# A change to a kernel

A Trainium2 kernel in raw Bass. Each change is traced through the code before it is run; then its result is given, and at the end why.

## The inputs

From the reference program:

~~~python
kernel_name = 'mk_perceiver_d2_seqx_r8_b15bf7'
~~~

The reference program's inputs, by name, type and shape:

~~~text
x: float32 [1, 64, 128]
ctx_1024: float32 [1, 6272, 128]
L0_xattn_Wq: float32 [128, 128]
L0_xattn_bq: float32 [128]
L0_xattn_Wk: float32 [128, 128]
L0_xattn_bk: float32 [128]
L0_xattn_Wv: float32 [128, 128]
L0_xattn_bv: float32 [128]
L0_xattn_Wo: float32 [128, 128]
L0_xattn_bo: float32 [128]
L0_attn_Wq: float32 [16, 64, 128]
L0_attn_bq: float32 [16, 64]
L0_attn_Wk: float32 [16, 64, 128]
L0_attn_bk: float32 [16, 64]
L0_attn_Wv: float32 [16, 64, 128]
L0_attn_bv: float32 [16, 64]
L0_attn_proj: float32 [1024, 128]
L0_ffn_router_w: float32 [128, 8]
L0_ffn_w1: float32 [8, 128, 128]
L0_ffn_w2: float32 [8, 128, 128]
L0_ffn_shared_gate_up: float32 [128, 256]
L0_ffn_shared_down: float32 [128, 128]
L0_ffn_shared_gate_w: float32 [128, 1]
L1_xattn_Wq: float32 [128, 128]
L1_xattn_bq: float32 [128]
L1_xattn_Wk: float32 [128, 128]
L1_xattn_bk: float32 [128]
L1_xattn_Wv: float32 [128, 128]
L1_xattn_bv: float32 [128]
L1_xattn_Wp: float32 [128, 128]
L1_xattn_bp: float32 [128]
L1_xattn_q_gamma: float32 [8]
L1_xattn_q_beta: float32 [8]
L1_xattn_k_gamma: float32 [8]
L1_xattn_k_beta: float32 [8]
L1_attn_qkv_w: float32 [384, 128]
L1_attn_qkv_b: float32 [384]
L1_attn_proj_w: float32 [128, 128]
L1_attn_proj_b: float32 [128]
L1_ffn_gate_w: float32 [128, 32]
L1_ffn_shared_gate_w: float32 [128, 256]
L1_ffn_shared_up_w: float32 [128, 256]
L1_ffn_shared_down_w: float32 [256, 128]
L1_ffn_routed_gate_w: float32 [32, 128, 256]
L1_ffn_routed_up_w: float32 [32, 128, 256]
L1_ffn_routed_down_w: float32 [32, 256, 128]
~~~

## The kernel

This version passes the check below. Parts that the changes do not touch are left out, as marked.

~~~python
from contextlib import ExitStack
import numpy as np
import concourse.bass as bass
from concourse import mybir
F32 = mybir.dt.float32
F32R = mybir.dt.float32r
U32 = mybir.dt.uint32
ALU = mybir.AluOpType
ACT = mybir.ActivationFunctionType
AX = mybir.AxisListType.X
P = 128
T = 64
D = 128
S = 6272
H = 16
DH = D // H
NG = 4
HG = H // NG
GC = HG * DH
GQ = HG * T
NT = S // P
BT = 4
NB = -(-NT // BT)
CW = BT * P
AUG = DH + 1
SH = 16
SD = 64
NP_ = SH // 2
E0, E1 = 8, 32
F0, F1 = 128, 256
EW = 3 * F1
EPS = 1e-5
XSCALE = DH ** -0.5
QROWS = 3 * GC
COPIES = P // GC
KC = [(0, 2), (2, 4), (4, 7), (7, 10), (10, NB)]
CTX_PIECES = [0, 512, 1536, 3072, 4608, S]
KEYS_AHEAD = 6
WARM = 4
KEY_COPIES = (0, 1, 0)
SHIFT_ROWS = (3, 7)
HALF = P // 2
STEPS_OF_GROUP = [[0]] + [[b, b + 1] for b in range(1, NB, 2)]
PROBS = 3
MAX_BANKS = (4, 5, 7)
ACC = 6
def pair_bank(k):
    return 4 + 2 * (k % 2)
def slot_list():
    out = [("shift", 0, 0)]
    for g in range(1, NG):
        out.append(("max", g, 0))
        if g > 1:
            out.append(("shift", g - 1, 0))
        out += [("max", g, k) for k in range(1, NB)]
    return out + [("shift", NG - 1, 0)]
SLOTS = slot_list()
EARLY_SLOTS = 2
def slots_of_steps():
    out, at = [], EARLY_SLOTS
    for n in range(NG * len(STEPS_OF_GROUP)):
        front, back = (0, 2) if n == 0 else (1, 1)
        out.append(([s for s in range(at, at + front) if s < len(SLOTS)],
                    [s for s in range(at + front, at + front + back) if s < len(SLOTS)]))
        at += front + back
    return out
STEP_SLOTS = slots_of_steps()
def uses(slots):
    return sum(2 if slot[0] == "max" else 1 for slot in slots)
MADE_OF_LAYER = NB + len(SLOTS)
READS_OF_LAYER = NB + uses(SLOTS)
def bank(s, p=0):
    return MAX_BANKS[(uses(SLOTS[:s]) + p) % 3]
def made(l, s):
    return l * MADE_OF_LAYER + NB + s
def reads_before(l, s):
    return l * READS_OF_LAYER + NB + uses(SLOTS[:s])
def score_bank(B):
    g, i = B // NB % NG, B % NB
    first = B - i
    return (2 * (first % 2), 2 - 2 * (first % 2), 4)[i % 3] if g + 1 == NG else 2 * (B % 2)
def score_user(B):
    return max((b for b in range(B - B % (NG * NB), B) if score_bank(b) == score_bank(B)), default=None)
STEPS = 2 * (NB + 1)
PE_KEYS = {"drain": 1, "o": 3, "x1": 6, "yT1": 7, "scores": 10, "probs": 11, "z": 12, "proj": 15, "ln2": 17, "y": 19,
           "yT3": 20, "q1": 21, "n1": 23}
PE_KEYS_IN_MAXIMA = {1: 24, 2: 25, 3: 26, 5: STEPS}
ACT_KEYS = {"drain": 3, "scores": 7, "vs": 12, "tab": 13, "sig": 17, "ln3": 19, "var": 20}
DVE_KEYS = {"ln1": 1, "qk": 2, "turned": 3, "z": 4, "h": 5, "hT": 6, "q1": 7, "n1": 8}
DVE_KEYS_IN_MAXIMA = {0: 9, 2: 10, 4: 11, 5: 12, 6: NB}
VALUE_BANKS = (5, 6, 3, 3, 1, 0, 1, 0, 1, 0, 1, 3, 2)
VALUES_IN_MAXIMA = {1: (2,), 3: (3,), 5: (4, 5), 6: (6,), 7: (7,), 8: (8,), 9: (9,), 12: (10,)}
ONE_VAR_BANK = 10
def var_bank(c):
    return 2 if c >= ONE_VAR_BANK else 2 + c % 2
def var_user(c):
    return max((b for b in range(c) if var_bank(b) == var_bank(c)), default=None)
def v_schedule(c):
    done = [0, 0, 1, 1, 2, 2] + [2 + min(6, -(-2 * n // 3)) + max(0, 3 * (n - 8) // 4) for n in range(NB)] + [NB - LAST_V]
    at = c + KEYS_AHEAD
    return range(done[at - 1] if at else 0, done[at] if c + 1 < NB else NB - LAST_V)
LAST_V = 2
def v_bank(l, c):
    return VALUE_BANKS[c] if l else 2 + c % 2
def v_user(l, c):
    return max((b for b in range(c) if v_bank(l, b) == v_bank(l, c)), default=None)
def width(c):
    return min(CW, S - c * CW)
def tiles(i):
    return min(BT, NT - i * BT)
HE_CHUNKS = [(0, 2), (2, 8), (8, 16), (16, 24), (24, E1)]
FIRST = [("wk0", P, D), ("bk0", P, 1)]
EARLY = [("wv0", P, D), ("wq0x3", P, NG * QROWS), ("bq0x3", QROWS, NG), ("wo0", P, D)]
LATE = [("wqa", P, SH * SD), ("wka", P, SH * SD), ("wva", P, SH * SD), ("proja", P, NP_ * D),
        ("bqa", P, NP_), ("bka", P, NP_), ("bva", P, SH),
        ("w1", P, (E0 + 2) * F0), ("w2", P, E0 * D), ("sdown0", P, D), ("router0", P, E0 + 1)]
CONST = [("ident", P, P), ("avg", P, P), ("sel", P, 2 * AUG), ("headmask", P, H), ("causal", P, T), ("iota", P, E1), ("cos", T, DH), ("sin", T, DH),
         ("qgb", QROWS, 2), ("kgb", P, 2), ("x", T, D)]
ROWS = [("bv0", T, D), ("bo0", T, D), ("bv1", T, D), ("bp1", T, D), ("bproj1", T, D), ("bqkv1", T, 3 * D)]
SMALL1 = [("wv1", P, D), ("wp1", P, D), ("wproj1", P, D), ("gate1", P, E1)]
RAW1 = [("wk1", P, D), ("wq1", P, D), ("cen", P, P), ("cen3", P, NG * QROWS), ("bk1", P, 1), ("bq1x3", QROWS, NG)]
TAIL1 = [("wqkv1", P, 3 * D), ("sgu1", P, 2 * F1), ("sdown1", P, 2 * D)]
PACKS = {"first": FIRST, "early": EARLY, "late": LATE, "const": CONST, "rows": ROWS, "small1": SMALL1, "raw1": RAW1, "tail1": TAIL1}
def words(pack):
    return sum(w for _, _, w in PACKS[pack])
NEAR = (3 * S - words("tail1")) // EW
assert (E1 - NEAR) * EW <= words("first") + words("early") + words("late")
def perceiver(nc, ctxT, packs, experts, out):
    with ExitStack() as ctx:
        def sb(name, shape, dt=F32):
            return ctx.enter_context(nc.sbuf_tensor(name, shape, dt))
        def sem(name):
            return ctx.enter_context(nc.semaphore(name))
        ps = ctx.enter_context(nc.psum_tensor("ps", [P, 8, 512], F32))
        arena = sb("arena", [P, 3 * S])
        ctx_sb, khi, klo = arena[:, 0:S], arena[:, S:2 * S], arena[:, 2 * S:3 * S]
        kst = sb("kst", [P, 2, S], F32R)
        qst = sb("qst", [P, NG, GQ], F32R)
        vaug = sb("vaug", [P, NT, H, AUG])
        prob = sb("prob", [P, PROBS, BT * GQ])
        w0 = sb("w0", [P, words("first") + words("early") + words("late")])
        consts = sb("consts", [P, words("const")])
        rows = sb("rows", [T, words("rows")])
        small1 = sb("small1", [P, words("small1")])
        wk1c = sb("wk1c", [P, D])
        wq1c = sb("wq1c", [P, D])
        qgb1 = sb("qgb1", [P, 2])
        spread = sb("spread", [P, P + COPIES - 1], F32R)
        qhl = sb("qhl", [P, 2 * T], F32R)
        bk1c = sb("bk1c", [P, 1])
        bk1g = sb("bk1g", [P, 1])
        bq1c = sb("bq1c", [P, 1])
        y = sb("y", [T, D])
        yT2 = sb("yT2", [P, 2 * T])
        attT = sb("attT", [P, T])
        avsb = sb("avsb", [P, GQ])
        eps_col = sb("eps_col", [P, 1])
# ... lines 158 to 187 left out
        SL = (E0 + 2) // 2
        QROW = GQ + 2 * T
# ... lines 190 to 196 left out
        def query_block(h):
            r = slice(h * GC, (h + 1) * GC)
            return qst[r, :, h * T:(h + 1) * T], ps[r, 4:8, QROW:QROW + T]
        def expert(e):
            return arena[:, e * EW:(e + 1) * EW] if e < NEAR else w0[:, (e - NEAR) * EW:(e - NEAR + 1) * EW]
# ... lines 202 to 209 left out
        k_split = sem("k_split")
        k_sq = sem("k_sq")
        k_var = sem("k_var")
        k_rstd = sem("k_rstd")
# ... lines 214 to 235 left out
        def nth(tag):
            return int(tag[2:]) + 1
        def ev(name):
            if name not in once:
                once[name] = sem(name)
            return once[name]
        block = ctx.enter_context(nc.Block())
        @block.sync
        def _(sp):
            def load(pack):
                t, at = base[pack]
                rmax = max(r for _, r, _ in PACKS[pack])
                sp.dma_start(t[0:rmax, at:at + words(pack)], packs[pack][0:rmax, :]).then_inc(in_pack[pack], 16)
            def stack(l, g, k):
                G = NG * l + g
                b0, b1 = KC[k]
                a, b = b0 * CW, min(b1 * CW, S)
                sp.wait_ge(k_split, l * NB + min(b1, NB))
                if G >= 2:
                    sp.wait_ge(scores_done, NB * (G - 2) + b1)
                else:
                    sp.wait_ge(ones_set, G + 1)
                for c, low in enumerate(KEY_COPIES):
                    sp.dma_start(kst[c:P:COPIES, G % 2, a:b].bitcast(F32),
                                 (klo if low else khi)[g * GC:(g + 1) * GC, a:b]).then_inc(in_stack[G % 2][k], 16)
            def load_experts(i, e0, e1):
                t, at = (arena, e0 * EW) if e0 < NEAR else (w0, (e0 - NEAR) * EW)
                sp.dma_start(t[:, at:at + (e1 - e0) * EW], experts[:, e0 * EW:e1 * EW]).then_inc(in_exp[i], 16)
            def ctx_piece(i):
                a, b = CTX_PIECES[i], CTX_PIECES[i + 1]
                sp.dma_start(ctx_sb[:, a:b], ctxT[:, a:b]).then_inc(in_ctx[i], 16)
# ... lines 267 to 282 left out
                    stack(0, g, k)
            sp.wait_ge(ev("l1_weights"), 1)
            load("late")
            for k in range(len(KC) + 1):
                if k < len(KC):
                    stack(1, 0, k)
                if k >= 1:
                    stack(1, 1, k - 1)
            sp.wait_ge(ev("ffn0_y"), 1)
            load_experts(1, NEAR, E1)
            sp.wait_ge(v_set, 2 * NB)
            first = S // EW
            load_experts(0, 0, first)
            for g in (2, 3):
                for k in range(len(KC)):
                    stack(1, g, k)
            for s in range(2):
                for k in range(len(KC)):
                    sp.wait_ge(in_stack[s][k], 48 * 4)
            load("tail1")
            load_experts(2, first, NEAR)
            sp.wait_ge(ev("out_ready"), 1)
            sp.dma_start(out, x).then_inc(out_stored, 16)
            sp.wait_ge(out_stored, 16)
        @block.gpsimd
        def _(pool):
            cols = kst[:, 0, :].bitcast(F32)
            nc.gpsimd.memset(cols[:, 0:2 * S // 3], 1.0)
            pool.wait_ge(ln_y, 1)
            nc.gpsimd.memset(cols[:, 2 * S // 3:S], 1.0).then_inc(ones_set, 1)
            pool.wait_ge(ones_set, 1)
            nc.gpsimd.memset(vaug[:, :, :, DH], 1.0).then_inc(v_ones, 1)
            pool.wait_ge(v_ones, 1)
            pool.wait_ge(q_ready, 2)
            nc.gpsimd.memset(kst[:, 1, :].bitcast(F32), 1.0).then_inc(ones_set, 1)
            pool.wait_ge(ones_set, 2)
            pool.wait_ge(av_done, NG * NB)
            for p in range(2):
                nc.gpsimd.memset(qst[p * HALF:p * HALF + GC, :, p * P + T:(p + 1) * P].bitcast(F32),
                                 0.0).then_inc(ev("shift_zero"), 1)
                pool.wait_ge(ev("shift_zero"), p + 1)
            for c in range(NB):
                a, b = c * CW, c * CW + width(c)
                pool.wait_ge(k_rstd, c + 1)
                nc.gpsimd.tensor_tensor(klo[:, a:b], klo[:, a:b], khi[:, a:b], ALU.mult).then_inc(k_scaled, 1)
        @block.scalar
        def _(act):
            n = [0]
            def link(ins):
                n[0] += 1
                ins.then_inc(act_step, 1)
                act.wait_ge(act_step, n[0])
            act.dma_start(consts[:, :], packs["const"]).then_inc(in_pack["const"], 16)
            nc.scalar.preload_act_table_set("natural_log_exp_and_others")
            def v_out(l, c):
                k = tiles(c)
                act.wait_ge(v_proj, l * NB + c + 1)
                nc.scalar.activation(vaug[:, BT * c:BT * c + k, :, 0:DH],
                                     ps[:, v_bank(l, c), 0:k * D].rearrange("p (t h d) -> p t h d", t=k, h=H),
                                     ACT.Copy).then_inc(v_set, 1)
            def keys0(c):
                a, b = c * CW, c * CW + width(c)
                act.wait_ge(k_proj, c + 1)
                nc.scalar.activation(khi[:, a:b].bitcast(F32R), ps[:, c % 2, 0:width(c)], ACT.Identity,
                                     bias=view["bk0"]).then_inc(k_full, 1)
            key_step = [0]
            def keys_until(n):
                for step in range(key_step[0], n):
                    c = step // 2
                    if step % 2 == 0 and 1 <= c < NB:
                        a, b = c * CW, c * CW + width(c)
                        act.wait_ge(k_proj, NB + c)
                        nc.scalar.activation(klo[:, a:b], ps[:, c % 2, 0:width(c)], ACT.Identity, bias=bk1g[:, 0:1],
                                             scale=view["kgb"][:, 0:1])
                        nc.scalar.activation(khi[:, a:b], ps[:, c % 2, 0:width(c)], ACT.Square,
                                             bias=bk1c[:, 0:1]).then_inc(k_sq, 1)
                    if step % 2 and c >= 1:
                        a, b = (c - 1) * CW, (c - 1) * CW + width(c - 1)
                        act.wait_ge(k_var, c)
                        link(nc.scalar.activation(khi[:, a:b], ps[:, var_bank(c - 1), 0:b - a], ACT.Ln, bias=eps_col[:, 0:1]))
                        nc.scalar.activation(khi[:, a:b], khi[:, a:b], ACT.Exp, scale=-0.5).then_inc(k_rstd, 1)
                    key_step[0] = step + 1
            def exps(l):
                for g in range(NG):
                    for i in range(NB):
                        G = NG * l + g
                        B = G * NB + i
                        if B >= PROBS:
                            act.wait_ge(av_done, B - PROBS + 1)
                        act.wait_ge(scores_done, B + 1)
                        b0, w = score_bank(B), tiles(i) * P
                        nc.scalar.activation(prob[:, B % PROBS, :].rearrange("p (u c) -> p u c", u=2)[:, :, 0:w],
                                             ps[:, b0:b0 + 2, 0:w], ACT.Exp, scale=XSCALE).then_inc(exp_done, 1)
                        if g >= 1 and i == 0:
                            act.wait_ge(av_done, NB * G)
                            if G >= 2:
                                act.wait_ge(o_ready, G - 1)
                            nc.scalar.activation(avsb[:, :], ps[:, ACC, 0:GQ], ACT.Copy).then_inc(acc_copied, 1)
                        if g == 0 and i == 0:
                            for v in range(NB - LAST_V, NB):
                                v_out(l, v)
            def stack_queries(l):
                act.wait_ge(ev(f"q{l}_rows"), 1)
                for h in range(HG // 2, HG):
                    last = nc.scalar.activation(*query_block(h), ACT.Copy)
                last.then_inc(q_ready, 1)
            def norm_std(tag):
                act.wait_ge(ln_var, nth(tag))
                link(nc.scalar.activation(lnv[:, 0:1], mv[:, 1:2], ACT.Ln, bias=eps_col[0:T, 0:1]))
                nc.scalar.activation(rstd[:, 0:1], lnv[:, 0:1], ACT.Exp, scale=-0.5).then_inc(ln_std, 1)
            act.wait_ge(ev("eps_set"), 1)
            norm_std("ln0")
            act.wait_ge(in_pack["first"], 16)
            for c in range(-KEYS_AHEAD, NB):
                if c + KEYS_AHEAD < NB:
                    keys0(c + KEYS_AHEAD)
                if c == 1 - KEYS_AHEAD:
                    stack_queries(0)
                for v in v_schedule(c):
                    v_out(0, v)
            exps(0)
            act.wait_ge(ev("l1_weights"), 1)
            for s in range(2):
                for k in range(len(KC)):
                    act.wait_ge(in_stack[s][k], 48 * 2)
            keys_until(ACT_KEYS["drain"])
            norm_std("ln1")
            keys_until(ACT_KEYS["scores"])
            act.wait_ge(ev("sa0_shifted"), 1)
            nc.scalar.activation(sa_s[:], sa_s[:], ACT.Exp, scale=SD ** -0.5).then_inc(ev("sa0_exp"), 1)
            act.wait_ge(ev("sa0_v"), 1)
            nc.scalar.activation(sa_v[:, 0:NP_ * SD], ps[:, 4, :], ACT.Copy).then_inc(ev("sa0_vs"), 1)
            keys_until(ACT_KEYS["vs"])
            norm_std("ln2")
            nc.scalar.preload_act_table_set("exp_and_others")
            keys_until(ACT_KEYS["tab"])
            act.wait_ge(ev("ffn0_negmax"), 1)
            nc.scalar.activation(stat[:, 0:E0], ps[:, 6, 0:E0], ACT.Exp, bias=stat[:, 8:9], accum_out=stat[:, 9:10])
            nc.scalar.activation(stat[:, 10:11], ps[:, 6, E0:E0 + 1], ACT.Tanh, scale=0.5).then_inc(ev("ffn0_exp"), 1)
            act.wait_ge(ev("ffn0_hidden"), 1)
            nc.scalar.activation(f0_sig[:], ps[:, 4:6, :].rearrange("p a b -> p (a b)")[:, 0:SL * F0],
                                 ACT.Tanh, scale=0.5).then_inc(ev("ffn0_sig"), 1)
            nc.scalar.preload_act_table_set("natural_log_exp_and_others")
            keys_until(ACT_KEYS["sig"])
            v_out(1, 0)
            norm_std("ln3")
            keys_until(ACT_KEYS["ln3"])
            act.wait_ge(ev("q1_ps"), 1)
            nc.scalar.activation(q_n[:, 0:T], ps[:, 4, GQ:GQ + T], ACT.Square, bias=bq1c[:, 0:1]).then_inc(ev("q1_sq"), 1)
            keys_until(ACT_KEYS["var"])
            act.wait_ge(ev("q1_var"), 1)
            link(nc.scalar.activation(q_n[:, T:2 * T], ps[:, 4, GQ + T:GQ + 2 * T], ACT.Ln, bias=eps_col[:, 0:1]))
            nc.scalar.activation(q_n[:, T:2 * T], q_n[:, T:2 * T], ACT.Exp, scale=-0.5).then_inc(ev("q1_std"), 1)
# ... lines 436 to 446 left out
            for u in range(2):
                half = sa_s[:, u * 4 * T:(u + 1) * 4 * T]
                act.wait_ge(ev("sa1_shifted"), u + 1)
                nc.scalar.activation(half, half, ACT.Exp, scale=DH ** -0.5).then_inc(ev("sa1_exp"), 1)
            act.wait_ge(ev("sa1_pT"), 2)
            nc.scalar.activation(sa_pT[0:T, 512:1024], ps[0:T, 4, :], ACT.Copy).then_inc(ev("sa1_pTs1"), 1)
            norm_std("ln5")
            nc.scalar.preload_act_table_set("exp_and_others")
            act.wait_ge(ev("top1"), 1)
            nc.scalar.activation(stat[0:T, 8:9], stat[0:T, 0:1], ACT.Tanh, scale=0.5).then_inc(ev("top1_tanh"), 1)
            act.wait_ge(ev("ffn1_shared"), 1)
            nc.scalar.activation(f1_sig[:, 1, :], ps[0:T, 5, 0:F1], ACT.Tanh, scale=0.5).then_inc(ev("shared_tanh"), 1)
            act.wait_ge(ev("top1_score"), 1)
            act.wait_ge(ev("ffn1_gu"), 1)
            nc.scalar.activation(f1_sig[:, 0, :], ps[0:T, 4, 0:F1], ACT.Tanh, scale=stat[0:T, 11:12]).then_inc(ev("ffn1_sig"), 1)
        @block.vector
        def _(dve):
            n = [0]
            def link(ins):
                n[0] += 1
                ins.then_inc(dve_step, 1)
                dve.wait_ge(dve_step, n[0])
            V = nc.vector
            def norm(tag, copies=1):
                link(V.bn_stats(st6[:, :], x))
                V.bn_aggr(mv[:, :], st6[:, :]).then_inc(ln_var, 1)
                dve.wait_ge(ln_var, nth(tag))
                dve.wait_ge(ln_std, nth(tag))
                V.tensor_scalar(y[:, :], x, mv[:, 0:1], rstd[:, 0:1], ALU.subtract, ALU.mult).then_inc(ln_y, 1)
                dve.wait_ge(ln_ps, nth(tag))
                V.tensor_copy(yT2[:, 0:copies * T].rearrange("p (c t) -> p c t", t=T),
                              ps[:, 7, 0:T].unsqueeze(1).to_broadcast([P, copies, T])).then_inc(ln_yT, 1)
            def stack_queries():
                for h in range(HG // 2):
                    last = V.tensor_copy(*query_block(h))
                last.then_inc(q_ready, 1)
            def max_pair(l, k):
                dve.wait_ge(max_made, l * MADE_OF_LAYER + k + 1)
                V.tensor_reduce(mx[:, :, k], ps[:, pair_bank(k):pair_bank(k) + 2, 0:width(k)], AX, ALU.max).then_inc(max_read, 1)
# ... lines 486 to 495 left out
                    r, c = slice(p * HALF, p * HALF + GC), slice(p * P, (p + 1) * P)
                    V.tensor_tensor(qst[r, g, c], qst[r, g, c].bitcast(F32), ps[r, bank(s), 0:P],
                                    ALU.subtract).then_inc(shift_ready, 1)
                dve.wait_ge(shift_ready, 2 * (NG * l + g + 1))
                dve.sem_inc(max_read, 1)
            def shift(reads):
                dve.wait_ge(max_read, reads)
                link(V.tensor_reduce(mtop[:, :], mx[:, :, :], AX, ALU.max))
                hi, lo = (mhl[:, :, r] for r in SHIFT_ROWS)
                link(V.tensor_copy(hi.bitcast(F32R), mtop[:, :]))
                V.tensor_tensor(lo.bitcast(F32R), mtop[:, :], hi, ALU.subtract).then_inc(shift_cols, 1)
            def copy_acc(G):
                dve.wait_ge(av_done, NB * (G + 1))
                dve.wait_ge(o_ready, G)
                V.tensor_copy(avsb[:, :], ps[:, ACC, 0:GQ]).then_inc(acc_copied, 1)
            key_step = [0]
            def keys_until(n):
                for c in range(key_step[0], min(n, NB)):
                    a, b = c * CW, c * CW + width(c)
                    dve.wait_ge(k_scaled, c + 1)
                    V.tensor_scalar(khi[:, a:b].bitcast(F32R), klo[:, a:b], view["kgb"][:, 1:2], None,
                                    ALU.add).then_inc(k_full, 1)
                    dve.wait_ge(k_full, NB + c + 1)
                    V.scalar_tensor_tensor(klo[:, a:b], klo[:, a:b], view["kgb"][:, 1:2], khi[:, a:b],
                                           ALU.add, ALU.subtract).then_inc(k_split, 1)
                    key_step[0] = c + 1
            def split(c):
                a, b = c * CW, c * CW + width(c)
                dve.wait_ge(k_full, c + 1)
                V.scalar_tensor_tensor(klo[:, a:b], ps[:, c % 2, 0:width(c)], view["bk0"], khi[:, a:b],
                                       ALU.add, ALU.subtract).then_inc(k_split, 1)
            def cross(l):
                G0 = NG * l
                for k in range(NB):
                    if l == 0 and k + KEYS_AHEAD < NB:
                        split(k + KEYS_AHEAD)
                    if l == 1:
                        keys_until(DVE_KEYS_IN_MAXIMA.get(k, 0))
                    max_pair(l, k)
                shift(reads_before(l, 0))
                for s in range(EARLY_SLOTS):
                    max_slot(l, s)
                for n, (front, back) in enumerate(STEP_SLOTS):
                    g, j = divmod(n, len(STEPS_OF_GROUP))
                    for s in front + back:
                        max_slot(l, s)
                    if l == 1 and g == NG - 1 and j == 1:
                        dve.wait_ge(ev("bias1_T"), 1)
                        V.tensor_copy(attT[:, :], ps[:, 7, 0:T]).then_inc(ev("bias1_Ts"), 1)
                        link(V.tensor_tensor(x, x, view["bp1"], ALU.add))
                        dve.wait_ge(ev("bias1_out"), 1)
                        link(V.tensor_tensor(x, ps[0:T, 7, D:2 * D], x, ALU.add))
                    if l == 0 and g == NG - 1 and j == 1:
                        dve.wait_ge(ev("l1_ps"), 1)
                        V.tensor_copy(wk1c[:, :], ps[:, 7, 0:D])
                        V.tensor_copy(bk1c[:, :], ps[:, 7, D:D + 1])
                        V.tensor_tensor(bk1g[:, :], ps[:, 7, D:D + 1], view["kgb"][:, 0:1], ALU.mult)
                        V.tensor_copy(bq1c[:, :], ps[:, 7, D + 1:D + 2])
                        V.tensor_copy(qgb1[0:QROWS, :], view["qgb"])
                        V.tensor_copy(qgb1[QROWS:P, :], ps[QROWS:P, 7, D + 2:D + 4]).then_inc(ev("l1_wk"), 1)
                        V.tensor_copy(wq1c[:, :], ps[:, 7, D + 4:2 * D + 4]).then_inc(ev("l1_weights"), 1)
                    if l == 0 and g == NG - 1 and j == 4:
                        for s in range(2):
                            for k in range(len(KC)):
                                dve.wait_ge(in_stack[s][k], 48 * 2)
                        dve.wait_ge(ev("l1_weights"), 1)
                        dve.wait_ge(ev("k1_first"), 1)
                        V.tensor_scalar(klo[:, 0:CW], ps[:, 7, 0:CW], bk1c[:, 0:1], view["kgb"][:, 0:1], ALU.add, ALU.mult)
                        link(V.tensor_scalar(khi[:, 0:CW], ps[:, 7, 0:CW], bk1c[:, 0:1], None, ALU.add))
                        V.tensor_tensor(khi[:, 0:CW], khi[:, 0:CW], khi[:, 0:CW], ALU.mult).then_inc(k_sq, 1)
                copy_acc(G0 + NG - 1)
            def cross_out(l, tag, bv=None, bo=None):
                dve.wait_ge(o_ready, NG * (l + 1))
                o = ps[:, ACC, GQ:GQ + H * AUG].rearrange("p (j a) -> p j a", a=2 * AUG)
                link(V.reciprocal(stat[:, 0:8], o[:, :, DH]))
                y4 = y[:, :].rearrange("p (j u a) -> p j u a", u=2, a=DH)
                for u in range(2):
                    r = slice(64 * u, 64 * u + 64)
                    att_ins = V.tensor_tensor(y4[:, :, u, :], o[r, :, u * AUG:u * AUG + DH],
                                              stat[r, 0:8].unsqueeze(2).to_broadcast([T, 8, DH]), ALU.mult)
                if bv is not None:
                    link(att_ins)
                    V.tensor_tensor(y[:, :], y[:, :], bv, ALU.add).then_inc(ev(f"{tag}_att"), 1)
                    link(V.tensor_tensor(x, x, bo, ALU.add))
                else:
                    att_ins.then_inc(ev(f"{tag}_att"), 1)
                dve.wait_ge(ev(f"{tag}_attps"), 1)
                V.tensor_copy(attT[:, :], ps[:, 6, 0:T]).then_inc(ev(f"{tag}_attT"), 1)
                dve.wait_ge(ev(f"{tag}_proj"), 1)
                link(V.tensor_tensor(x, ps[0:T, 6, 128:256], x, ALU.add))
            def shifted_scores(tag):
                s3 = sa_s[:].rearrange("p (j k) -> p j k", k=T)
                scores3 = ps[:, 6, :].rearrange("p (j k) -> p j k", k=T)
                dve.wait_ge(ev(f"{tag}_scores"), 1)
                link(V.tensor_reduce(stat[:, 0:8], scores3, AX, ALU.max))
                V.tensor_tensor(s3, scores3, stat[:, 0:8].unsqueeze(2).to_broadcast([P, 8, T]),
                                ALU.subtract).then_inc(ev(f"{tag}_shifted"), 1)
            V.memset(flat[:, 0:P], 0.0).then_inc(ev("zeros"), 1)
            V.memset(eps_col[:, :], EPS).then_inc(ev("eps_set"), 1)
            V.memset(qst[:, :, :].bitcast(F32), 0.0)
            V.memset(mhl[:, :, :], 0.0)
            link(V.memset(spread[:, :].bitcast(F32), 0.0))
            dve.wait_ge(in_pack["const"], 16)
            V.tensor_reduce(spread[:, COPIES - 1::COPIES], ident.rearrange("p (g j) -> p j g", g=NG), AX,
                            ALU.max).then_inc(ev("spread"), 1)
            V.tensor_reduce(mask4[:, :], view["headmask"].rearrange("p (g j) -> p j g", g=NG), AX, ALU.max)
            norm("ln0")
            dve.wait_ge(in_pack["first"], 16)
            split(0)
            dve.wait_ge(in_pack["early"], 16)
            dve.wait_ge(ev("q0_ps"), 1)
            link(V.tensor_copy(q_h, ps[:, 6, GQ:GQ + T]))
            V.tensor_tensor(q_l, ps[:, 6, GQ:GQ + T], q_h.bitcast(F32), ALU.subtract).then_inc(ev("q0_n"), 1)
            dve.wait_ge(ev("q0_rows"), 1)
            stack_queries()
            for c in range(1, KEYS_AHEAD):
                split(c)
            cross(0)
            dve.wait_ge(in_pack["rows"], 16)
            cross_out(0, "x0", view["bv0"], view["bo0"])
            norm("ln1")
            keys_until(DVE_KEYS["ln1"])
            dve.wait_ge(ev("sa0_q"), 1)
            V.tensor_tensor(sa_q[:, 0:NP_ * T].rearrange("p (j q) -> p j q", q=T), ps[:, 4, :].rearrange("p (j q) -> p j q", q=T),
                            view["bqa"].unsqueeze(2).to_broadcast([P, NP_, T]), ALU.add)
            dve.wait_ge(ev("sa0_k"), 1)
            V.tensor_tensor(sa_k[:].rearrange("p (j q) -> p j q", q=T), ps[:, 5, :].rearrange("p (j q) -> p j q", q=T),
                            view["bka"].unsqueeze(2).to_broadcast([P, NP_, T]), ALU.add).then_inc(ev("sa0_qk"), 1)
            keys_until(DVE_KEYS["qk"])
            shifted_scores("sa0")
            s3 = sa_s[:].rearrange("p (j k) -> p j k", k=T)
            dve.wait_ge(ev("sa0_exp"), 1)
            link(V.tensor_reduce(stat[:, 8:16], s3, AX, ALU.add))
            link(V.reciprocal(stat[:, 8:16], stat[:, 8:16]))
            V.tensor_tensor(s3, s3, stat[:, 8:16].unsqueeze(2).to_broadcast([P, 8, T]),
                            ALU.mult).then_inc(ev("sa0_probs"), 1)
            dve.wait_ge(ev("sa0_pT"), 1)
            V.tensor_copy(sa_pT[:, 0:NP_ * T], ps[:, 5, :]).then_inc(ev("sa0_pTs"), 1)
            keys_until(DVE_KEYS["turned"])
# ... lines 635 to 641 left out
            for r in (slice(0, T), slice(T, P)):
                link(V.scalar_tensor_tensor(x, ps[r, 7, 0:D], SD ** -0.5, x, ALU.mult, ALU.add))
            norm("ln2", 2)
            dve.wait_ge(ev("ffn0_logits"), 1)
            lg = stat[:, 16:16 + E0]
# ... lines 647 to 679 left out
            for r in (slice(0, T), slice(T, P)):
                link(V.tensor_tensor(x, ps[r, 4, 0:D], x, ALU.add))
            norm("ln3")
            keys_until(DVE_KEYS["q1"])
            dve.wait_ge(ev("q1_std"), 1)
# ... lines 685 to 692 left out
            cross(1)
            cross_out(1, "x1")
            norm("ln4")
            dve.wait_ge(ev("sa1_qkps"), 1)
# ... lines 697 to 758 left out
            EC = 8
# ... lines 760 to 782 left out
        def _(pe):
            mm = nc.tensor.matmul
            def one(out_, lhsT, rhs, start=True, stop=True):
                return mm(out_, lhsT, rhs, start=start, stop=stop, skip_group_check=True)
            key_step = [0]
            def keys_until(n):
                for step in range(key_step[0], n):
                    c = step // 2
                    if step % 2 == 0 and 1 <= c < NB:
                        key_chunk(1, c, wk1c[:, :])
                    if step % 2 and c >= 1:
                        var_chunk(c - 1)
                    key_step[0] = step + 1
            def keep_busy(n, free=0):
                for _ in range(n):
                    one(ps[:, free, 0:2 * P], ident, view["sel"][:, 0:1].to_broadcast([P, 2 * P]))
            def yT_of(tag):
                pe.wait_ge(ln_y, nth(tag))
                nc.tensor.transpose(ps[:, 7, 0:T], y[:, :], ident[0:T, 0:T]).then_inc(ln_ps, 1)
                pe.wait_ge(ln_yT, nth(tag))
            def query_rows(l):
                pe.wait_ge(ev(f"q{l}_n"), 1)
                for c, part in enumerate((q_h, q_h, q_l)):
                    for g in range(NG):
                        r = slice(g * GC, (g + 1) * GC)
                        last = one(ps[:, 4 + g, QROW:QROW + T], spread[r, COPIES - 1 - c:COPIES - 1 - c + P], part[r, :],
                                   start=(c == 0), stop=(c == 2))
                last.then_inc(ev(f"q{l}_rows"), 1)
            def key_chunk(l, c, w):
                a, b = c * CW, c * CW + width(c)
                if l == 0:
                    for i in range(len(in_ctx)):
                        if CTX_PIECES[i] <= a < CTX_PIECES[i + 1]:
                            pe.wait_ge(in_ctx[i], 16)
                if c >= 2:
                    pe.wait_ge(k_split if l == 0 else k_sq, c - 1)
                one(ps[:, c % 2, 0:width(c)], w, ctx_sb[:, a:b]).then_inc(k_proj, 1)
            def var_chunk(c):
                a, b = c * CW, c * CW + width(c)
                pe.wait_ge(k_sq, c + 1)
                if var_user(c) is not None:
                    pe.wait_ge(k_rstd, var_user(c) + 1)
                one(ps[:, var_bank(c), 0:width(c)], view["avg"], khi[:, a:b]).then_inc(k_var, 1)
            def v_chunk(l, c, w):
                if v_user(l, c) is not None:
                    pe.wait_ge(v_set, l * NB + v_user(l, c) + 1)
                for t in range(tiles(c)):
                    a = (BT * c + t) * P
                    last = one(ps[:, v_bank(l, c), t * D:(t + 1) * D], ctx_sb[:, a:a + P], w)
                last.then_inc(v_proj, 1)
            def stack_there(G, k):
                for j, (b0, b1) in enumerate(KC):
                    if b0 == k:
                        pe.wait_ge(in_stack[G % 2][j], 48 * (G // 2 + 1))
            def half_scores(G, k, banks):
                a, b = k * CW, k * CW + width(k)
                for p in range(2):
                    r = slice(p * HALF, (p + 1) * HALF)
                    last = one(ps[:, banks[p], 0:width(k)], qst[r, G % NG, p * P:(p + 1) * P], kst[r, G % 2, a:b])
                last.then_inc(max_made, 1)
            def max_pair(l, k):
                stack_there(NG * l, k)
                if k >= 2:
                    pe.wait_ge(max_read, l * READS_OF_LAYER + k - 1)
                half_scores(NG * l, k, (pair_bank(k), pair_bank(k) + 1))
            def max_slot(l, s):
                kind, g, k = SLOTS[s]
                G = NG * l + g
# ... lines 851 to 860 left out
            def scores(G, i):
                B = NB * G + i
# ... lines 863 to 879 left out
            def weighted(G, i):
                B = NB * G + i
                g = G % NG
                pe.wait_ge(exp_done, B + 1)
                if i == 0 and G >= 1:
                    pe.wait_ge(acc_copied, G)
                for p in range(2):
                    for t in range(tiles(i)):
                        h = HG * g + 2 * p
                        last = one(ps[32 * t:32 * t + 2 * AUG, ACC, p * P:(p + 1) * P],
                                   vaug[:, BT * i + t, h:h + 2, :].rearrange("p h a -> p (h a)"),
                                   prob[:, B % PROBS, p * BT * P + t * P:p * BT * P + (t + 1) * P],
                                   start=(i == 0 and p == 0), stop=(i == NB - 1))
                last.then_inc(av_done, 1)
            def gather(G):
                g = G % NG
                pe.wait_ge(acc_copied, G + 1)
                for p in range(2):
                    c = GQ + (2 * g + p) * 2 * AUG
                    last = one(ps[:, ACC, c:c + 2 * AUG], avsb[:, p * P:(p + 1) * P], view["sel"][:, 0:2 * AUG], start=False)
                last.then_inc(o_ready, 1)
            def cross(l, wv):
                G0 = NG * l
                for s in range(EARLY_SLOTS):
                    max_slot(l, s)
                before = []
                for n, (front, back) in enumerate(STEP_SLOTS):
                    g, j = divmod(n, len(STEPS_OF_GROUP))
                    here = [(G0 + g, i) for i in STEPS_OF_GROUP[j]]
                    for s in front:
                        max_slot(l, s)
                    for G, i in here:
                        scores(G, i)
                    if n == 0:
                        for v in range(NB - LAST_V, NB):
                            v_chunk(l, v, wv)
                    for m, s in enumerate(back):
                        max_slot(l, s)
                        if n == 0:
                            if m == 0:
                                pe.wait_ge(v_set, (l + 1) * NB - 1)
                            keep_busy(2, 3)
                    for G, i in before:
                        weighted(G, i)
                    if j == 1 and g >= 1:
                        gather(G0 + g - 1)
                    if l == 1 and g == NG - 1 and j == 1:
                        pe.wait_ge(max_read, 2 * READS_OF_LAYER)
                        nc.tensor.transpose(ps[:, 7, 0:T], view["bv1"], ident[0:T, 0:T]).then_inc(ev("bias1_T"), 1)
                    if l == 1 and g == NG - 1 and j == 2:
                        pe.wait_ge(ev("bias1_Ts"), 1)
                        one(ps[0:T, 7, D:2 * D], attT[:, :], view["wp1"]).then_inc(ev("bias1_out"), 1)
                    if l == 0 and g == NG - 1 and j == 1:
                        pe.wait_ge(in_pack["raw1"], 16)
                        pe.wait_ge(max_read, READS_OF_LAYER)
                        one(ps[:, 7, 0:D], view["wk1"], view["cen"])
                        one(ps[:, 7, D:D + 1], view["cen"], view["bk1"])
                        for q in range(NG):
                            one(ps[q * GC:(q + 1) * GC, 7, D + 1:D + 2], view["cen"][0:QROWS, 0:GC], view["bq1x3"][:, q:q + 1])
                        one(ps[QROWS:P, 7, D + 2:D + 4], ident[0:QROWS, 0:GC], view["qgb"])
                        one(ps[:, 7, D + 4:2 * D + 4], view["wq1"], view["cen"]).then_inc(ev("l1_ps"), 1)
                    if l == 0 and g == NG - 1 and j == 4:
                        pe.wait_ge(ev("l1_weights"), 1)
                        one(ps[:, 7, 0:CW], wk1c[:, :], ctx_sb[:, 0:CW]).then_inc(ev("k1_first"), 1)
                    before = here
                if l == 0:
                    pe.wait_ge(ev("l1_weights"), 1)
                    keys_until(PE_KEYS["drain"])
                for G, i in before:
                    weighted(G, i)
                if l == 0:
                    pe.wait_ge(k_sq, 1)
                    keep_busy(1, 7)
                gather(G0 + NG - 1)
            def cross_out(w, tag, steps=0):
                keys_until(steps)
                pe.wait_ge(ev(f"{tag}_att"), 1)
                nc.tensor.transpose(ps[:, 6, 0:T], y[:, :], ident[0:T, 0:T]).then_inc(ev(f"{tag}_attps"), 1)
                pe.wait_ge(ev(f"{tag}_attT"), 1)
                one(ps[0:T, 6, 128:256], attT[:, :], w).then_inc(ev(f"{tag}_proj"), 1)
            def causal_mask(bnk, heads=4):
                one(ps[:, bnk, 0:heads * T], ident, view["causal"].unsqueeze(1).to_broadcast([P, heads, T]), stop=False)
            pe.wait_ge(ev("zeros"), 1)
            for _ in range(WARM):
                one(ps[:, 3, 0:2 * P], flat[:, 0:P], flat[:, 0:1].to_broadcast([P, 2 * P]))
            pe.wait_ge(in_pack["first"], 16)
            key_chunk(0, 0, view["wk0"])
            pe.wait_ge(in_pack["const"], 16)
            pe.wait_ge(ln_y, nth("ln0"))
            nc.tensor.transpose(ps[:, 7, 0:T], y[:, :], ident[0:T, 0:T]).then_inc(ln_ps, 1)
            pe.wait_ge(in_pack["early"], 16)
            for g in range(NG):
                r = slice(g * GC, (g + 1) * GC)
                one(ps[r, 6, GQ:GQ + T], ident[0:QROWS, 0:GC], view["bq0x3"][:, g:g + 1].to_broadcast([QROWS, T]), stop=False)
            pe.wait_ge(ln_yT, nth("ln0"))
            for g in range(NG):
                r = slice(g * GC, (g + 1) * GC)
                last = one(ps[r, 6, GQ:GQ + T], view["wq0x3"][:, g * QROWS:g * QROWS + GC], yT[:, :], start=False)
            last.then_inc(ev("q0_ps"), 1)
            keep_busy(1, 3)
            for c in range(-KEYS_AHEAD, NB):
                if 0 < c + KEYS_AHEAD < NB:
                    key_chunk(0, c + KEYS_AHEAD, view["wk0"])
                if c == 1 - KEYS_AHEAD:
                    pe.wait_ge(ev("spread"), 1)
                    query_rows(0)
                if c == 0:
                    pe.wait_ge(q_ready, 2)
                if c >= 0:
                    max_pair(0, c)
                for v in v_schedule(c):
                    v_chunk(0, v, view["wv0"])
            pe.wait_ge(v_ones, 1)
            cross(0, view["wv0"])
            cross_out(view["wo0"], "x0", PE_KEYS["o"])
            keys_until(PE_KEYS["x1"])
            yT_of("ln1")
            keys_until(PE_KEYS["yT1"])
            pe.wait_ge(in_pack["late"], 16)
            for w, bnk, made_here in (("wqa", 4, "sa0_q"), ("wka", 5, "sa0_k")):
                for h in range(SH):
                    last = one(ps[64 * (h % 2):64 * (h % 2) + 64, bnk, (h // 2) * T:(h // 2 + 1) * T],
                               view[w][:, h * SD:(h + 1) * SD], yT[:, :])
                last.then_inc(ev(made_here), 1)
            causal_mask(6, 8)
            pe.wait_ge(ev("sa0_qk"), 1)
            for j in range(NP_):
                for r in (slice(0, 64), slice(64, P)):
                    last = one(ps[r, 6, j * T:(j + 1) * T], sa_q[r, j * T:(j + 1) * T], sa_k[r, j * T:(j + 1) * T], start=False)
            last.then_inc(ev("sa0_scores"), 1)
            for k in range(2):
                last = one(ps[64 * k:64 * k + 64, 4, :], yT[:, :], view["wva"][:, k * 512:(k + 1) * 512])
            last.then_inc(ev("sa0_v"), 1)
            keys_until(PE_KEYS["scores"])
            pe.wait_ge(ev("sa0_probs"), 1)
            for j in (0, 4, 1, 5, 2, 6, 3, 7):
                last = one(ps[64 * (j // 4):64 * (j // 4) + 64, 5, (j % 4) * P:(j % 4 + 1) * P], sa_s[:, j * T:(j + 1) * T], ident)
            last.then_inc(ev("sa0_pT"), 1)
            keys_until(PE_KEYS["probs"])
            pe.wait_ge(ev("sa0_vs"), 1)
            pe.wait_ge(ev("sa0_pTs"), 1)
# ... lines 1021 to 1026 left out
            last.then_inc(ev("sa0_z"), 1)
            keys_until(PE_KEYS["z"])
            pe.wait_ge(ev("sa0_zT"), 1)
            zT = sa_k[:].rearrange("p (s r) -> p r s", r=NP_)
# ... lines 1031 to 1033 left out
            last.then_inc(ev("sa0_proj"), 1)
            keys_until(PE_KEYS["proj"])
            yT_of("ln2")
            one(ps[:, 6, 0:E0 + 1], yT2[:, :], view["router0"]).then_inc(ev("ffn0_logits"), 1)
            hid = ps[:, 4:6, :].rearrange("p a b -> p (a b)")
# ... lines 1039 to 1041 left out
            last.then_inc(ev("ffn0_hidden"), 1)
            keys_until(PE_KEYS["ln2"])
            keep_busy(2, 7)
            pe.wait_ge(ev("ffn0_h"), 1)
# ... lines 1046 to 1057 left out
            last.then_inc(ev("ffn0_y"), 1)
            keys_until(PE_KEYS["y"])
            v_chunk(1, 1, view["wv1"])
            yT_of("ln3")
            keys_until(PE_KEYS["yT3"])
            one(ps[:, 4, GQ:GQ + T], wq1c[:, :], yT[:, :]).then_inc(ev("q1_ps"), 1)
            keys_until(PE_KEYS["q1"])
            pe.wait_ge(ev("q1_sq"), 1)
            one(ps[:, 4, GQ + T:GQ + 2 * T], view["avg"], q_n[:, 0:T]).then_inc(ev("q1_var"), 1)
            keys_until(PE_KEYS["n1"])
            pe.wait_ge(v_set, NB + 2)
            pe.wait_ge(k_rstd, 9)
# ... lines 1070 to 1073 left out
            for c in range(NB):
                max_pair(1, c)
                keys_until(PE_KEYS_IN_MAXIMA.get(c, 0))
                for v in VALUES_IN_MAXIMA.get(c, ()):
                    if v == 2:
                        pe.wait_ge(k_rstd, 10)
                    if v == 4:
                        pe.wait_ge(k_sq, NB)
                    v_chunk(1, v, view["wv1"])
            cross(1, view["wv1"])
            keep_busy(2)
            cross_out(view["wp1"], "x1")
            keep_busy(4)
            for bnk, a, b in ((4, 0, 2 * D), (5, 2 * D, 3 * D)):
# ... lines 1088 to 1166 left out
def _constants():
# ... lines 1168 to 1174 left out
    c["cen3"] = np.concatenate([np.tile(cen[:, g * GC:(g + 1) * GC], (1, 3)) for g in range(NG)], axis=1)
# ... lines 1176 to 1182 left out
    c["iota"] = np.tile(np.arange(E1, dtype=np.float32), (P, 1))
# ... lines 1184 to 1190 left out
def _blocks(w, n):
    return w.reshape(n, P, -1).transpose(1, 0, 2).reshape(P, -1)
def _layout(i):
    a = dict(_constants())
    rep = lambda v: np.broadcast_to(v[None, :], (T, v.shape[0]))
    g3 = lambda w: np.concatenate([np.tile(w[:, g * GC:(g + 1) * GC], (1, 3)) for g in range(NG)], axis=1)
    b3 = lambda b: np.tile(b.reshape(NG, GC).T, (3, 1))
# ... lines 1198 to 1204 left out
    a["bva"] = np.tile(i["L0_attn_bv"].T, (2, 1))
# ... lines 1206 to 1217 left out
    gb = np.stack([np.tile(i["L1_xattn_q_gamma"], H), np.tile(i["L1_xattn_q_beta"], H)], axis=1)
    a["qgb"] = gb[:QROWS]
    a["kgb"] = np.stack([np.tile(i["L1_xattn_k_gamma"], H), np.tile(i["L1_xattn_k_beta"], H)], axis=1)
# ... lines 1221 to 1237 left out
def kernel(**inputs):
    import concourse.bacc as _bacc
    from concourse.bass_utils import run_bass_kernel_spmd as _run
    i = {k: np.asarray(v) for k, v in inputs.items()}
    ctxT, packs, experts = _layout(i)
    arrays = {"in_ctxT": ctxT, "in_experts": experts, **{"in_" + n: a for n, a in packs.items()}}
    nc = _bacc.Bacc("TRN2", target_bir_lowering=False, num_devices=1)
    aps = {n: nc.dram_tensor(n, a.shape, mybir.dt.from_np(a.dtype), kind="ExternalInput").ap() for n, a in arrays.items()}
    out = nc.dram_tensor("out", (T, D), F32, kind="ExternalOutput").ap()
    perceiver(nc, aps["in_ctxT"], {n: aps["in_" + n] for n in packs}, aps["in_experts"], out)
    r = _run(nc, [arrays], core_ids=[0])
    return r.results[0]["out"].reshape(1, T, D)
~~~

## The check

Each version is built for the chip and then run in the instruction-level simulator with its race detector on. The run must end, and the outputs must be finite and agree with the reference within bounds. A version can fail by a data race, a semaphore race, a deadlock, NaN or inf, wrong values, a read of memory that it has not written, or a refusal by the build. The simulator fills memory that was never written with NaN and refuses most reads of bytes that still belong to an earlier tile.

## Change 1, to the kernel above

~~~diff
--- before.py
+++ after.py
@@ -82,10 +82,10 @@
 def score_user(B):
     return max((b for b in range(B - B % (NG * NB), B) if score_bank(b) == score_bank(B)), default=None)
 STEPS = 2 * (NB + 1)
-PE_KEYS = {"drain": 1, "o": 3, "x1": 6, "yT1": 7, "scores": 10, "probs": 11, "z": 12, "proj": 15, "ln2": 17, "y": 19,
+PE_KEYS = {"drain": 3, "o": 4, "x1": 6, "yT1": 7, "scores": 10, "probs": 11, "z": 12, "proj": 15, "ln2": 17, "y": 19,
            "yT3": 20, "q1": 21, "n1": 23}
 PE_KEYS_IN_MAXIMA = {1: 24, 2: 25, 3: 26, 5: STEPS}
-ACT_KEYS = {"drain": 3, "scores": 7, "vs": 12, "tab": 13, "sig": 17, "ln3": 19, "var": 20}
+ACT_KEYS = {"drain": 4, "scores": 7, "vs": 12, "tab": 13, "sig": 17, "ln3": 19, "var": 20}
 DVE_KEYS = {"ln1": 1, "qk": 2, "turned": 3, "z": 4, "h": 5, "hT": 6, "q1": 7, "n1": 8}
 DVE_KEYS_IN_MAXIMA = {0: 9, 2: 10, 4: 11, 5: 12, 6: NB}
 VALUE_BANKS = (5, 6, 3, 3, 1, 0, 1, 0, 1, 0, 1, 3, 2)
@@ -349,6 +349,9 @@
             def keys_until(n):
                 for step in range(key_step[0], n):
                     c = step // 2
+                    if step == 0:
+                        act.wait_ge(ev("k1_first_sq"), 1)
+                        act.sem_inc(k_sq, 1)
                     if step % 2 == 0 and 1 <= c < NB:
                         a, b = c * CW, c * CW + width(c)
                         act.wait_ge(k_proj, NB + c)
@@ -562,7 +565,7 @@
                         dve.wait_ge(ev("k1_first"), 1)
                         V.tensor_scalar(klo[:, 0:CW], ps[:, 7, 0:CW], bk1c[:, 0:1], view["kgb"][:, 0:1], ALU.add, ALU.mult)
                         link(V.tensor_scalar(khi[:, 0:CW], ps[:, 7, 0:CW], bk1c[:, 0:1], None, ALU.add))
-                        V.tensor_tensor(khi[:, 0:CW], khi[:, 0:CW], khi[:, 0:CW], ALU.mult).then_inc(k_sq, 1)
+                        V.tensor_tensor(khi[:, 0:CW], khi[:, 0:CW], khi[:, 0:CW], ALU.mult).then_inc(ev("k1_first_sq"), 1)
                 copy_acc(G0 + NG - 1)
             def cross_out(l, tag, bv=None, bo=None):
                 dve.wait_ge(o_ready, NG * (l + 1))
@@ -948,7 +951,7 @@
                 for G, i in before:
                     weighted(G, i)
                 if l == 0:
-                    pe.wait_ge(k_sq, 1)
+                    pe.wait_ge(ev("k1_first_sq"), 1)
                     keep_busy(1, 7)
                 gather(G0 + NG - 1)
             def cross_out(w, tag, steps=0):
~~~

### Trace

1. The diff, in order.
- `PE_KEYS`: "drain" 1→3, "o" 3→4. This moves PE steps 1 to 3 (key chunk 1 in PSUM bank 1, variance chunk 0 in bank 2).
- `ACT_KEYS`: "drain" 3→4. ACT step 3 (Ln, Exp on `khi[:, 0:512]`) now precedes `norm_std("ln1")`.
- ACT `keys_until`: at step 0, a wait on a new semaphore `k1_first_sq`, then `act.sem_inc(k_sq, 1)`.
- DVE's first square increments `k1_first_sq` instead of `k_sq`.
- The PE wait before `keep_busy(1, 7)` names `k1_first_sq`.

2. PE drain. S=6272 gives NT=49, NB=13. `keys_until(3)` runs steps 0, 1, 2. Steps 0 and 1 have c=0 and emit nothing. Step 2 is `key_chunk(1, 1, wk1c)`: c<2, so no semaphore wait, and it writes `ps[:, 1, 0:512]`. Is bank 1 free? In layer 0, g=3, first=39 is odd, so `score_bank` is (2, 0, 4)[i%3]. Banks 0-1 last hold i=10 (B=49); i=11 uses 4-5 and i=12 uses 2-3. The final step runs `weighted` for the preceding (9, 10), with `pe.wait_ge(exp_done, B + 1)` at 50, before the drain. The Exp that reads bank 1 has finished, and the Exps still running read 4-5 and 2-3. The maxima of groups 1 to 3 use only 4, 5, 7. The matmul's `wk1c` stands behind the `l1_weights` wait printed just above the drain.

3. PE "o". `keys_until(4)` in `cross_out` runs step 3, `var_chunk(0)`, writing bank 2. Bank 2's last reader is the Exp of i=12, B=51. `weighted(3, 12)` waits for exp_done 52 earlier on the same queue, so that read is over. Its input `khi[:, 0:512]` needs the DVE square; `pe.wait_ge(k_sq, 1)` is now met by ACT's relay, which follows `act.wait_ge(ev("k1_first_sq"), 1)`. The square increments at completion, so the data is in place.

4. Could k_sq reach 1 by the wrong increment? Key chunk 1 now comes early, so ACT's Square of chunk 1 could overtake DVE's square if both raised k_sq. In the new code every printed k_sq increment is on ACT: the `sem_inc` at step 0, then the Squares at steps 2, 4 and so on. The `sem_inc` runs in the sequencer before Square 1 is pushed, so 1 always means chunk 0 and 2 means chunk 1. The step-0 branch runs once, because `key_step` advances. `k1_first_sq` has one increment and is waited on at 1 by ACT and PE.

5. Is a sequencer increment safe as a completion signal here? The Trainium skill's PSUM page warns that a trailing sequencer increment does not wait for earlier engine work. What it vouches for here is DVE's square, already awaited by semaphore, not ACT work in flight. The method itself appears in the passing code as `dve.sem_inc(max_read, 1)`.

6. Is there a deadlock? ACT, after exps(0), waits for `l1_weights` and in_stack 96, then k1_first_sq. DVE raises it at g=3, j=4 from `k1_first` and the same stacks. Next ACT needs k_proj NB+1=14, from the PE drain, then k_var 1 from PE's `cross_out`. Before that PE needs exp_done 52 (exps ended), k1_first_sq, and acc_copied 4 for `gather(3)`. ACT gave three copies within exps; DVE `copy_acc` gives the fourth from av_done 52 and o_ready 3. PE's k_sq 1 comes from ACT's step 0, before either blocked ACT step. No cycle forms.

7. Next trips: PE "x1" runs step 4 (bank 0, k_sq≥1) and step 5 (bank 3, k_sq≥2, supplied by ACT step 2 in its drain). "yT1" runs step 6, k_sq≥2. ACT's `norm_std("ln1")` needs x0_proj, which PE issues before "x1". After it ACT steps 4 to 6 find k_proj 15, k_var 2, k_proj 16. A late trip: chunk 12 waits k_sq 11 and PE's `k_sq, NB` at 13 equals relay plus 12 Squares.

8. ACT step 3 overwrites `khi[:, 0:512]` after k_var 1, when PE has read the squares. `link` orders Ln before Exp. Pool then multiplies `klo[:, 0:512]` after k_rstd 1; DVE's klo write precedes, on its FIFO, the square whose signal reaches Pool through ACT. ACT's klo and khi writes at 512:1024 stay behind the in_stack 96 waits.

9. `keep_busy(1, 7)` overwrites bank 7. DVE's two bank-7 reads precede the linked square, and k1_first_sq rises only after it. The same fact is carried under a new name.

10. `max_slot` and `scores` are partly left out; the bank reasoning rests on the printed `score_bank` and `MAX_BANKS`. No fault was found. The riskiest new access is the early write of bank 1, closed by `pe.wait_ge(exp_done, B + 1)` for B=49; the mixed-producer k_sq is closed by the ACT relay. The forecast is a pass.

Verdict before the run: it passes the check (chance of passing: 89 in 100).

### Result

The version passed the check. It also gave the right result on a Trainium2 chip.

## Why change 1 passed

A near version failed with a semaphore race:

~~~text
SemaphoreRace: Activation (I-564) increments semaphore 131:k_sq from 1 to 2 and is not ordered after PE (I-2917)'s wait for it >= 1, which can be met by DVE (I-1159) (incremented it to 1) and also by this update: on hardware the wait may pass after either.
~~~

From that version to this one:

~~~diff
--- before.py
+++ after.py
@@ -350,4 +350,7 @@
                 for step in range(key_step[0], n):
                     c = step // 2
+                    if step == 0:
+                        act.wait_ge(ev("k1_first_sq"), 1)
+                        act.sem_inc(k_sq, 1)
                     if step % 2 == 0 and 1 <= c < NB:
                         a, b = c * CW, c * CW + width(c)
@@ -563,5 +566,5 @@
                         V.tensor_scalar(klo[:, 0:CW], ps[:, 7, 0:CW], bk1c[:, 0:1], view["kgb"][:, 0:1], ALU.add, ALU.mult)
                         link(V.tensor_scalar(khi[:, 0:CW], ps[:, 7, 0:CW], bk1c[:, 0:1], None, ALU.add))
-                        V.tensor_tensor(khi[:, 0:CW], khi[:, 0:CW], khi[:, 0:CW], ALU.mult).then_inc(k_sq, 1)
+                        V.tensor_tensor(khi[:, 0:CW], khi[:, 0:CW], khi[:, 0:CW], ALU.mult).then_inc(ev("k1_first_sq"), 1)
                 copy_acc(G0 + NG - 1)
             def cross_out(l, tag, bv=None, bo=None):
@@ -949,5 +952,5 @@
                     weighted(G, i)
                 if l == 0:
-                    pe.wait_ge(k_sq, 1)
+                    pe.wait_ge(ev("k1_first_sq"), 1)
                     keep_busy(1, 7)
                 gather(G0 + NG - 1)
~~~

The place most likely to break is `k_sq`, because the earlier drain brings key chunk 1 forward. `keys_until(3)` on PE now issues `key_chunk(1, 1, ...)` before the last `weighted` calls, so ACT's Square of chunk 1 can run about when DVE squares chunk 0.

In the near version DVE raised `k_sq` itself. DVE (I-1159) takes it to 1 and Activation (I-564), the Square of chunk 1, which is ACT's first printed `k_sq` increment, raises it from 1 to 2. Nothing ordered that second increment after PE's wait (I-2917) for >= 1, nor after DVE's increment, so the message says the wait may be met by either. PE could then go on with chunk 0's square unfinished.

The passing version gives DVE's square its own semaphore, `k1_first_sq`. ACT's step 0 runs `act.wait_ge(ev("k1_first_sq"), 1)` and then `act.sem_inc(k_sq, 1)`, before its first Square. All printed increments of `k_sq` now come from ACT in one order, and 1 implies that chunk 0 is done. PE's wait before `keep_busy(1, 7)` names `k1_first_sq`, which has a single increment. The rule, that a wait must not be open to either of two unordered increments, comes from the message.

The trace in hindsight. The forecast was right. Step 4 decided it: it named the overtaking Square and closed it with the relay through ACT. Recounted: NB=13, B=49 and exp_done 50 for bank 1, B=51 and 52 for bank 2, k_proj 14, and 13 as relay plus 12 Squares all hold. Step 5 leaned partly on `dve.sem_inc(max_read, 1)` in the passing code, but its main ground, the awaited square, stands by itself. Step 10 names the left-out `max_slot` and `scores`; the bank reasoning of steps 2 and 3 rests on the printed `score_bank`. The result settles that doubt and the deadlock question of step 6 for the simulator, and the chip run gave the right result.

To carry over. When work is moved earlier so that a second engine's increment of a shared counting semaphore can come near the first engine's, check for each wait on it that every increment it does not count is ordered after the wait or after the increments it counts; relaying the first signal through the second engine's queue gives that order.
